# Vector engine schedule in `attend_edges`: `front`, which computes the gather columns, is issued earlier in the unit loop

A Trainium2 kernel in raw Bass, reviewed for correctness before it was run.

## The reference

~~~python
import numpy as np
import jax
import jax.numpy as jnp
def _softmax(x, axis=-1):
    return jax.nn.softmax(x, axis=axis)
def _gelu(x):
    return jax.nn.gelu(x, approximate=True)
def _silu(x):
    return jax.nn.silu(x)
def _sigmoid(x):
    return jax.nn.sigmoid(x)
def _layernorm(x, axis=-1, eps=1e-5):
    m = jnp.mean(x, axis=axis, keepdims=True)
    v = jnp.var(x, axis=axis, keepdims=True)
    return (x - m) / jnp.sqrt(v + eps)
def _scatter_add(tgt, idx, src, axis=0):
    return tgt.at[idx].add(src)
def _segment_sum(src, seg, n):
    return jax.ops.segment_sum(src, seg, n)
kernel_name = 'mk_adj_preln_d1_adj_512_c38185'
def setup_inputs(seed: int = 0):
    np.random.seed(seed)
    _w = jnp.asarray
    def _rec_inputs():
        import jax
        import jax.numpy as jnp
        _gk = jax.random.key(seed)
        x = -0.0005963 + 1.001 * jax.random.normal(jax.random.fold_in(_gk, 1), (6144, 512), jnp.float32)
        _w = (1.0 + jnp.arange(6144, dtype=jnp.float32)) ** -0.5
        _w = _w / _w.mean()
        _pij = jnp.clip(0.000651042 * _w[:, None] * _w[None, :], 0.0, 1.0)
        _a = jax.random.uniform(jax.random.fold_in(_gk, 2), (6144, 6144)) < _pij
        adj = _a.astype(jnp.int32)
        return x, adj
    x, adj = _rec_inputs()
    def _L0_gnn_setup():
        import jax, jax.numpy as jnp
        import numpy as np
        N = 6144
        IN_FEATS = 512
        OUT_FEATS = 64
        NHEADS = 8
        ALPHA = 0.2
        NEG_BIG = -9000000000000000.0
        key = jax.random.key(seed)
        k_x, k_adj, k_w, k_a1, k_a2 = jax.random.split(key, 5)
        x = jax.random.normal(k_x, (N, IN_FEATS), dtype=jnp.float32)
        adj = jax.random.randint(k_adj, (N, N), 0, 2, dtype=jnp.int32)
        gain = 1.414
        bw = gain * np.sqrt(6.0 / (IN_FEATS + OUT_FEATS))
        W = jax.random.uniform(k_w, (NHEADS, IN_FEATS, OUT_FEATS), jnp.float32, -bw, bw)
        ba = gain * np.sqrt(6.0 / (OUT_FEATS + 1))
        a1 = jax.random.uniform(k_a1, (NHEADS, OUT_FEATS), jnp.float32, -ba, ba)
        a2 = jax.random.uniform(k_a2, (NHEADS, OUT_FEATS), jnp.float32, -ba, ba)
        return {'x': x, 'adj': adj, 'W': W, 'a1': a1, 'a2': a2}
    _L0_gnn_all = _L0_gnn_setup()
    _L0_gnn_in = {k: v for k, v in _L0_gnn_all.items() if k in ('W', 'a1', 'a2', )}
    del _L0_gnn_all
    return {
        "x": x,
        "adj": adj,
        "L0_gnn_W": _L0_gnn_in["W"],
        "L0_gnn_a1": _L0_gnn_in["a1"],
        "L0_gnn_a2": _L0_gnn_in["a2"],
    }
def reference(x, adj, L0_gnn_W, L0_gnn_a1, L0_gnn_a2):
    import jax
    import jax.numpy as jnp
    def _L0_gnn_ref(x, adj, W, a1, a2):
        import jax, jax.numpy as jnp
        import numpy as np
        N = 6144
        IN_FEATS = 512
        OUT_FEATS = 64
        NHEADS = 8
        ALPHA = 0.2
        NEG_BIG = -9000000000000000.0
        h = jnp.einsum('ni,hif->hnf', x, W)
        s1 = jnp.einsum('hnf,hf->hn', h, a1)
        s2 = jnp.einsum('hnf,hf->hn', h, a2)
        scores = jax.nn.leaky_relu(s1[:, :, None] + s2[:, None, :], negative_slope=ALPHA)
        scores = jnp.where(adj[None] > 0, scores, NEG_BIG)
        att = jax.nn.softmax(scores, axis=-1)
        out = jnp.einsum('hnm,hmf->hnf', att, h)
        out = jnp.transpose(out, (1, 0, 2)).reshape(N, NHEADS * OUT_FEATS)
        return jax.nn.elu(out)
    h = jnp.maximum(_layernorm(x, axis=-1), 0.0)
    x = x + _L0_gnn_ref(h, adj, L0_gnn_W, L0_gnn_a1, L0_gnn_a2)
    return x
_drawn_inputs = setup_inputs
def setup_inputs(seed=0):
    import zlib
    import numpy as np
    out = dict(_drawn_inputs(seed))
    spreads = {}
    factors = {}
    for name, (base, spread) in spreads.items():
        noise = np.random.default_rng([zlib.crc32(name.encode()), seed]).standard_normal(out[name].shape)
        drawn = base * np.exp(spread * noise) if base else spread * noise
        out[name] = jnp.asarray(drawn.astype(out[name].dtype))
    for name, factor in factors.items():
        out[name] = (out[name] * factor).astype(out[name].dtype)
    return out
~~~

## The kernel before

This version passed the check below.

Parts that the change does not touch are left out, as marked.

~~~python
import concourse.bass as bass
from concourse import mybir
from contextlib import ExitStack
F32 = mybir.dt.float32
BF16 = mybir.dt.bfloat16
I32 = mybir.dt.int32
ALU = mybir.AluOpType
ACT = mybir.ActivationFunctionType
AX = mybir.AxisListType
P = 128
N = 6144
D = 512
H = 8
F = 64
HF = H * F
TILES = N // P
KC = D // P
TABLE = HF + H
EPS = 1e-5
ALPHA = 0.2
NEG_BIG = -9e15
FLAG_SPREAD = 60.0
STEP = 1 << 14
INFO = 2 + 2 * H
GROUP = 1024
GROUPS = N // GROUP
XB = 6
EARLY = 30
HALF = N // 2
COPY_TILES, COPY_ROWS = 2, 8
COPIED = tuple(range(0, 22, COPY_TILES))
KEPT = 4
PACK = 4
# ... lines 34 to 72 left out
VISITS = make_visits()
V = len(VISITS)
SLOTS = {"A": 40, "B": 24, "C": 16}
COUNT = {"A": 8, "B": 12, "C": 36}
FIRST = {"A": 0, "B": 8, "C": 20}
SEGMENTS = max(len(v.segments) for v in VISITS)
LAYOUTS = {1: even_shares(16), 2: even_shares(8), 12: even_shares(4)}
DIRECT = max(v.direct for v in VISITS)
WIDEST = 10
EARLY_VISITS = next(k for k, v in enumerate(VISITS) if v.tile >= EARLY)
EARLY_KINDS = (("A", 0, 8), ("B", 8, 20), ("C", 20, EARLY_VISITS))
# ... lines 84 to 105 left out
UNITS = make_units()
U = len(UNITS)
GROUPED = [u for u in UNITS if u.last]
BLOCKS = max(u.blocks for u in UNITS)
RESTS = max(u.rests for u in UNITS)
# ... lines 111 to 249 left out
def setup(nc, sb, x, adj, W, a1, a2):
    with ExitStack() as ctx:
        a_rows = ctx.enter_context(nc.sbuf_tensor("a_rows", [P, 2, H, F], F32))
        product = ctx.enter_context(nc.sbuf_tensor("product", [P, 2, 2, H, F], F32))
        w_loaded, a_loaded, ones_set = (ctx.enter_context(nc.semaphore(n)) for n in ("w_loaded", "a_loaded", "ones_set"))
        product_done, folded = (ctx.enter_context(nc.semaphore(n)) for n in ("product_done", "folded"))
# ... lines 256 to 337 left out
def project_and_scan(nc, sb, x, adj, table, out):
    x_rows, x_loaded = sb["x_rows"], sb["x_loaded"]
    HB = 3
# ... lines 341 to 353 left out
    with ExitStack() as ctx:
        def buf(name, shape, dtype=F32):
            return ctx.enter_context(nc.sbuf_tensor(name, shape, dtype))
        def psum(name, shape):
            return ctx.enter_context(nc.psum_tensor(name, shape, F32))
        def sem(name):
            return ctx.enter_context(nc.semaphore(name))
# ... lines 361 to 573 left out
def plan(nc, sb, table):
    E, kinds = EARLY_VISITS, EARLY_KINDS
    with ExitStack() as ctx:
        def buf(name, shape, dtype=F32):
            return ctx.enter_context(nc.sbuf_tensor(name, shape, dtype))
        def sem(name):
            return ctx.enter_context(nc.semaphore(name))
# ... lines 581 to 585 left out
        psA = ctx.enter_context(nc.psum_tensor("psA", [P, 512], F32))
        psB = ctx.enter_context(nc.psum_tensor("psB", [P, 512], F32))
        psC = ctx.enter_context(nc.psum_tensor("psC2", [P, 512], F32))
        psD = ctx.enter_context(nc.psum_tensor("psD2", [P, 512], F32))
# ... lines 590 to 679 left out
def attend_edges(nc, sb, x, adj, table, out):
    AHEAD, TURNS, RING, LOW = 3, 4, 36, HF // 2
    late = next(u for u, w in enumerate(UNITS) if w.tile >= EARLY)
    COUNTED = late - 6
# ... lines 684 to 689 left out
    E = next(k for k, v in enumerate(VISITS) if v.tile >= EARLY)
# ... lines 691 to 701 left out
    with ExitStack() as ctx:
        def buf(name, shape, dtype=F32):
            return ctx.enter_context(nc.sbuf_tensor(name, shape, dtype))
        def psum(name, shape):
            return ctx.enter_context(nc.psum_tensor(name, shape, F32))
        def sem(name):
            return ctx.enter_context(nc.semaphore(name))
# ... lines 709 to 826 left out
            def facts_out(u):
                if u >= U:
                    return
                w = UNITS[u]
                if u >= AHEAD:
                    act.wait_ge(shifted, u - AHEAD + 1)
                s, p0 = w.slots, VISITS[w.parts[0]].place
                own_rows = sb["info" + w.kind][:, p0:p0 + w.n, s + 2:s + INFO].unsqueeze(2).to_broadcast([P, w.n, w.direct, 2 * H])
                nc.scalar.activation(by_part(sides[:, u % AHEAD, 0:w.directs], w), own_rows, ACT.Copy)
                act.wait_ge(looked_up, u + 1)
                nc.scalar.activation(looked(facts[:, u % AHEAD], w, 2), looked(psC, w)[:, :, 0:s + 2], ACT.Copy).then_inc(facts_done, 1)
                nc.scalar.activation(sides[:, u % AHEAD, w.directs:w.blocks], looked(psC, w)[:, :, s + 2:s + INFO], ACT.Copy).then_inc(sides_done, 1)
            def grow(g):
                w, o = GROUPED[g], g % 4
                act.wait_ge(agg_done, g + 1)
                if g >= 4:
                    act.wait_ge(laid[o] if lies_in_output(GROUPED[g - 4]) else stored[o], out_written(g - 4))
                nc.scalar.activation(result[:, o, 0:w.tiles], agg[:, g % 2, 0:w.tiles], ACT.Relu, scale=-1.0).then_inc(below_done, 1)
                act.wait_ge(below_done, g + 1)
                nc.scalar.activation(result[:, o, 0:w.tiles], result[:, o, 0:w.tiles], ACT.Exp, scale=-1.0).then_inc(grown_done, 1)
            def store(u):
                if u < 0 or not UNITS[u].last or lies_in_output(UNITS[u]) or kept(UNITS[u]):
                    return
                g, w = UNITS[u].group, UNITS[u]
                act.wait_ge(x_added[g % 4], out_written(g))
                act.dma_start(ot[:, w.tile:w.tile + w.tiles], result[:, g % 4, 0:w.tiles]).then_inc(stored[g % 4], 16)
            act.wait_ge(made, 1)
            square(0)
            square(1)
            facts_out(0)
            square(2)
            facts_out(1)
            square(3)
            facts_out(2)
            for item, r in zip(act_items, act_round):
                if r < 0:
                    pack(nc, act, sb, *item)
            for u, w in enumerate(UNITS):
                due = [item for item, r in zip(act_items, act_round) if r == u]
                act.wait_ge(shifted, u + 1)
                nc.scalar.activation(psW[:, 0:w.blocks], score[:, 2, 0:w.blocks], ACT.Exp).then_inc(weights, 1)
                nc.scalar.activation(nodes[:, node_at[u]:node_at[u] + w.blocks, HF:TABLE], score[:, 2, 0:w.blocks], ACT.Exp).then_inc(weights_kept, 1)
                facts_out(u + 3)
                square(u + 4)
                for item in due[:1]:
                    pack(nc, act, sb, *item)
                if u >= 1 and UNITS[u - 1].last:
                    grow(UNITS[u - 1].group)
                for item in due[1:]:
                    pack(nc, act, sb, *item)
                store(u - 4)
            grow(UNITS[U - 1].group)
            for u in range(U - 4, U):
                store(u)
        @block.vector
        def _(dve):
            dve.wait_ge(made, 2)
            def own(u):
                if u >= U:
                    return
                w = UNITS[u]
                for i, v in enumerate(w.parts):
                    span = slice(i * w.rest * P, (i + 1) * w.rest * P)
                    dve.wait_ge(squared, owned[u] + i + 1)
                    nc.vector.tensor_scalar(owner[:, u % 2, span], owner[:, u % 2, span], sb["half_sq"][:, v:v + 1],
                                            None, ALU.is_lt).then_inc(owners, 1)
            def front(u):
                if u >= U:
                    return
                w = UNITS[u]
                s, q = w.slots, w.rests
                rows = looked(facts[:, u % AHEAD], w, 2)
                pick = chosen[:, 0:q * s].rearrange("p (q s) -> p q s", s=s)
                dve.wait_ge(facts_done, u + 1)
                nc.vector.tensor_tensor(slot[:, 0:q].rearrange("p (a r) -> p a r", a=w.n),
                                        list_no[:, 0:w.rest].unsqueeze(1).to_broadcast([P, w.n, w.rest]),
                                        rows[:, :, s].rearrange("p (a r) -> p a r", a=w.n), ALU.subtract).then_inc(front_step, 1)
                dve.wait_ge(front_step, 3 * u + 1)
                nc.vector.tensor_tensor(pick, edge_no[:, 0:s].unsqueeze(1).to_broadcast([P, q, s]),
                                        slot[:, 0:q].unsqueeze(2).to_broadcast([P, q, s]), ALU.is_equal).then_inc(front_step, 1)
                dve.wait_ge(front_step, 3 * u + 2)
                nc.vector.tensor_tensor(pick, pick, rows[:, :, 0:s], ALU.mult).then_inc(front_step, 1)
                dve.wait_ge(front_step, 3 * u + 3)
                if u >= AHEAD:
                    dve.wait_ge(gathered[u % AHEAD], landed(u - AHEAD))
                with nc.allow_low_precision(reason="whole numbers, of which one at most is not zero"):
                    nc.vector.tensor_reduce(column[:, u % AHEAD, 0:q], pick, AX.X, ALU.add).then_inc(columns, 1)
            def turn(u):
                if u >= U:
                    return
                w = UNITS[u]
                q, s = w.rests, w.slots
                if u >= TURNS:
                    dve.wait_ge(summed, u - TURNS + 1)
                dve.wait_ge(facts_done, u + 1)
                nc.vector.tensor_tensor(to_row[:, u % TURNS, 0:q], edge_no[:, 1:P + 1].unsqueeze(1).to_broadcast([P, q, P]),
                                        looked(facts[:, u % AHEAD], w, 2)[:, :, s + 1:s + 2].to_broadcast([P, q, P]),
                                        ALU.is_equal).then_inc(turned, 1)
            def score_edges(u):
                w = UNITS[u]
                k, b, n0 = u % AHEAD, w.blocks, node_at[u]
                dve.wait_ge(gathered[k], landed(u))
                dve.wait_ge(sides_done, u + 1)
                nc.vector.tensor_tensor(score[:, 0, 0:b], nodes[:, n0:n0 + b, HF:TABLE], sides[:, k, 0:b, 0:H], ALU.add).then_inc(added_s, 1)
                dve.wait_ge(added_s, u + 1)
                nc.vector.scalar_tensor_tensor(score[:, 1, 0:b], score[:, 0, 0:b], ALPHA, score[:, 0, 0:b],
                                               ALU.mult, ALU.max).then_inc(leaky, 1)
                dve.wait_ge(leaky, u + 1)
                if u >= 1:
                    dve.wait_ge(weights_kept, u)
                nc.vector.tensor_tensor(score[:, 2, 0:b], score[:, 1, 0:b], sides[:, k, 0:b, H:2 * H], ALU.subtract).then_inc(shifted, 1)
            def weigh(u):
                w = UNITS[u]
                n0 = node_at[u]
                dve.wait_ge(weights, u + 1)
                for lo, hi in ((0, w.directs), (w.directs, w.blocks)):
                    rows = by_head(nodes[:, n0 + lo:n0 + hi, 0:HF])
                    nc.vector.tensor_tensor(rows, rows, psW[:, lo:hi].unsqueeze(3).to_broadcast([P, hi - lo, H, F]),
                                            ALU.mult).then_inc(weighted, 1)
            def normalise(g):
                w, u = group_of(g)
                o = g % 2
                dve.wait_ge(summed, u + 1)
                nc.vector.reciprocal(recip[:, 0:w.tiles], psP[:, o, 1:1 + w.tiles, LOW:TABLE - LOW]).then_inc(recips, 1)
                dve.wait_ge(recips, g + 1)
                if g >= 2:
                    dve.wait_ge(bent, g - 1)
                for k, sums in enumerate((psP[:, o, 0, 0:w.tiles * LOW].rearrange("p (a d) -> p a d", a=w.tiles), psP[:, o, 1:1 + w.tiles, 0:LOW])):
                    ins = nc.vector.tensor_tensor(by_half(agg[:, o, 0:w.tiles, k * LOW:(k + 1) * LOW]), by_half(sums),
                                                  recip[:, 0:w.tiles, k * H // 2:(k + 1) * H // 2].unsqueeze(3)
                                                  .to_broadcast([P, w.tiles, H // 2, F]), ALU.mult)
                ins.then_inc(agg_done, 1)
            def finish(g):
                w, o = GROUPED[g], g % 4
                dve.wait_ge(grown_done, g + 1)
                ins = nc.vector.scalar_tensor_tensor(result[:, o, 0:w.tiles], result[:, o, 0:w.tiles], -1.0, agg[:, g % 2, 0:w.tiles],
                                                     ALU.add, ALU.max)
                if not kept(w):
                    ins.then_inc(bent, 1)
                    return
                ins.then_inc(bare, 1)
                first = w.tile - (TILES - KEPT)
                dve.wait_ge(x_here, 16)
                dve.wait_ge(bare, 1 + sum(kept(v) for v in GROUPED[:g]))
                nc.vector.tensor_tensor(result[:, o, 0:w.tiles], result[:, o, 0:w.tiles], x_kept[:, first:first + w.tiles],
                                        ALU.add).then_inc(bent, 1)
            steps = [0]
            def did(ins):
                steps[0] += 1
                ins.then_inc(late_step, 1)
            def settle():
                dve.wait_ge(late_step, steps[0])
            def count_late():
                info, s, flags = sb["infoC"], SLOTS["C"], sb["flags"]
                dve.wait_ge(sb["cut_step"], cut_count(TILES))
                dve.wait_ge(sb["checked"], 2 * TILES)
                dve.wait_ge(late_cleared, 1)
                did(nc.vector.tensor_scalar(used[:], info[:, E0:E0 + LV, 0:s], 0.0, None, ALU.is_gt))
                for v0, v1 in runs(E, V, lambda v: v.direct):
                    d = VISITS[v0].direct
                    did(nc.vector.tensor_copy(rising[:, v0 - E:v1 - E, 0:d], info[:, v0 - FIRST["C"]:v1 - FIRST["C"], 0:d]))
                settle()
                did(nc.vector.tensor_reduce(degree[:], used[:], AX.X, ALU.add))
                did(nc.vector.tensor_reduce(late_sums[:], sb["sums"][:, EARLY:TILES], AX.X, ALU.add))
                settle()
                did(nc.vector.tensor_scalar(late_sums[:], late_sums[:], -64.0 * N, None, ALU.add))
                did(nc.vector.tensor_tensor(listed[:], degree[:], sb["taken"][:, E:V], ALU.subtract))
                did(nc.vector.tensor_scalar(empty[:], degree[:], 0.0, None, ALU.is_equal))
                settle()
                nc.vector.tensor_scalar(listed[:], listed[:], 0.0, None, ALU.max).then_inc(late_counted, 1)
                did(nc.vector.scalar_tensor_tensor(rising[:, :, 0:1], empty[:].unsqueeze(2), float(N + 1), rising[:, :, 0:1],
                                                   ALU.mult, ALU.add))
                did(nc.vector.scalar_tensor_tensor(flags[:, EARLY:TILES], degree[:], 17.0, late_sums[:],
                                                   ALU.mult, ALU.not_equal))
                dve.wait_ge(late_counted, 1)
                did(nc.vector.tensor_scalar(half[:], listed[:], 0.5, None, ALU.mult))
                settle()
                did(nc.vector.tensor_copy(sb["column"][:, E:V], rising[:]))
                did(nc.vector.tensor_tensor(sb["half_sq"][:, E:V], half[:], half[:], ALU.mult))
            def place_late():
                info, s, flags = sb["infoC"], SLOTS["C"], sb["flags"]
                settle()
                dve.wait_ge(late_placed, 1)
                did(nc.vector.scalar_tensor_tensor(sb["neg_centre"][:, E:V], psC[:, 0:LV], 1.0, half[:], ALU.mult, ALU.add))
                did(nc.vector.tensor_tensor(info[:, E0:E0 + LV, s:s + 1], psC[:, 0:LV].unsqueeze(2),
                                            sb["taken"][:, E:V].unsqueeze(2), ALU.subtract))
                for v0, v1 in runs(E, V, lambda v: v.rest):
                    did(nc.vector.tensor_scalar(flags[:, TILES + v0:TILES + v1], psC[:, LV + v0 - E:LV + v1 - E],
                                                float(P * VISITS[v0].rest), None, ALU.is_gt))
                settle()
                nc.vector.tensor_scalar(sb["neg_centre"][:, E:V], sb["neg_centre"][:, E:V], -1.0, 0.5,
                                        ALU.mult, ALU.add).then_inc(late_planned, 1)
                nc.vector.tensor_reduce(worst[:], flags[:], AX.X, ALU.max).then_inc(worst_ready, 1)
            own(0)
            own(1)
            front(0)
            turn(0)
            own(2)
            front(1)
            turn(1)
            for u in range(U):
                front(u + 2)
                score_edges(u)
                own(u + 3)
                if u >= 2 and UNITS[u - 2].last:
                    finish(UNITS[u - 2].group)
                weigh(u)
                turn(u + 2)
                if u >= 1 and UNITS[u - 1].last:
                    normalise(UNITS[u - 1].group)
                for (t, n), r in zip(dve_items, dve_round):
                    if r == u:
                        scan_step(nc, dve, sb, t, n, EARLY)
                if u == COUNTED:
                    rank_last(nc, dve, sb, TILES - 1)
                    count_late()
                if u == COUNTED + 1:
                    place_late()
            finish(UNITS[U - 2].group)
            normalise(UNITS[U - 1].group)
            finish(UNITS[U - 1].group)
            dve.wait_ge(worst_summed, 1)
            nc.vector.tensor_scalar(flag_f[:], psC[0:1, 0:1], 0.0, None, ALU.is_gt).then_inc(late_step, 1)
            dve.wait_ge(late_step, steps[0] + 1)
            nc.vector.tensor_copy(sb["flag"][:], flag_f[:]).then_inc(late_step, 1)
        @block.tensor
        def _(pe):
            def look_up(u):
                if u >= U:
                    return
                w = UNITS[u]
                pe.wait_ge(owners, owned[u + 1])
                if u >= 1:
                    pe.wait_ge(sides_done, u)
                if u > COUNTED + 3:
                    pe.wait_ge(late_planned, 1)
                rows = looked(psC, w)
                for i, v in enumerate(w.parts):
                    for q in range(i * w.rest, (i + 1) * w.rest):
                        mm = nc.tensor.matmul(rows[:, q], owner[:, u % 2, q * P:(q + 1) * P], sb["info" + w.kind][:, VISITS[v].place],
                                              start=True, stop=True)
                mm.then_inc(looked_up, 1)
            def sum_rows(u):
                w, o, n0 = UNITS[u], UNITS[u].group % 2, node_at[u]
                if w.first and w.group >= 2:
                    pe.wait_ge(agg_done, w.group - 1)
                for i in range(w.n):
                    to, opens, ends = (0, w.first and i == 0, w.last and i == w.n - 1) if w.tiles < w.n else (i, w.first, w.last)
                    pe.wait_ge(weighted, 2 * u + 1)
                    pe.wait_ge(weights_kept, u + 1)
                    low, high = psP[:, o, 0, to * LOW:(to + 1) * LOW], psP[:, o, 1 + to, 0:TABLE - LOW]
                    for j in range(w.direct):
                        n, a = n0 + i * w.direct + j, opens and j == 0
                        nc.tensor.matmul(low, sb["ident"][:], nodes[:, n, 0:LOW], start=a, stop=False)
                        nc.tensor.matmul(high, sb["ident"][:], nodes[:, n, LOW:TABLE], start=a, stop=False)
                    pe.wait_ge(weighted, 2 * u + 2)
                    pe.wait_ge(turned, u + 1)
                    for j in range(w.rest):
                        r, z = i * w.rest + j, ends and j == w.rest - 1
                        n = n0 + w.directs + r
                        nc.tensor.matmul(low, to_row[:, u % TURNS, r], nodes[:, n, 0:LOW], start=False, stop=z)
                        mm = nc.tensor.matmul(high, to_row[:, u % TURNS, r], nodes[:, n, LOW:TABLE], start=False, stop=z)
                mm.then_inc(summed, 1)
            look_up(0)
            look_up(1)
            look_up(2)
            for u in range(U):
                look_up(u + 3)
                sum_rows(u)
                if u == COUNTED:
                    pe.wait_ge(late_counted, 1)
                    pe.wait_ge(sides_done, u + 4)
                    nc.tensor.matmul(psC[:, 0:LV], sb["earlier"][:], listed[:], start=True, stop=True)
                    nc.tensor.matmul(psC[:, LV:2 * LV], sb["ones"][:], listed[:], start=True, stop=True).then_inc(late_placed, 1)
            pe.wait_ge(worst_ready, 1)
            pe.wait_ge(sides_done, U)
            nc.tensor.matmul(psC[0:1, 0:1], worst[:], sb["ones"][:, 0:1], start=True, stop=True).then_inc(worst_summed, 1)
def lay_out_s2(nc, sb, s2_rows):
    BATCH = 4
    with ExitStack() as ctx:
        s2T = ctx.enter_context(nc.sbuf_tensor([H, N], F32))
        ps = ctx.enter_context(nc.psum_tensor([P, 2, 512], F32))
        transposed = ctx.enter_context(nc.semaphore())
        copied = ctx.enter_context(nc.semaphore())
        copied_odd = ctx.enter_context(nc.semaphore("copied_odd"))
        stored = ctx.enter_context(nc.semaphore())
        stored_too = ctx.enter_context(nc.semaphore("stored_too"))
        block = ctx.enter_context(nc.Block())
        @block.tensor
        def _(pe):
            for b in range(TILES // BATCH):
                if b >= 2:
                    pe.wait_ge(copied_odd if b % 2 else copied, b // 2)
                for j in range(BATCH):
                    mm = nc.tensor.transpose(ps[0:H, b % 2, j * P:(j + 1) * P], S2(sb)[:, b * BATCH + j], sb["ident"][:])
                mm.then_inc(transposed, 1)
        @block.vector
        def _(dve):
            for b in range(0, TILES // BATCH, 2):
                dve.wait_ge(transposed, b + 1)
                nc.vector.tensor_copy(s2T[:, b * 512:(b + 1) * 512], ps[0:H, 0]).then_inc(copied, 1)
        @block.scalar
        def _(act):
            for b in range(1, TILES // BATCH, 2):
                act.wait_ge(transposed, b + 1)
                nc.scalar.activation(s2T[:, b * 512:(b + 1) * 512], ps[0:H, 1], ACT.Copy).then_inc(copied_odd, 1)
        @block.sync
        def _(sp):
            sp.wait_ge(copied, TILES // BATCH // 2)
            sp.wait_ge(copied_odd, TILES // BATCH // 2)
            sp.dma_start(s2_rows[0:H // 2], s2T[0:H // 2]).then_inc(stored, 16)
            sp.wait_ge(stored, 16)
        @block.gpsimd
        def _(pool):
            pool.wait_ge(copied, TILES // BATCH // 2)
            pool.wait_ge(copied_odd, TILES // BATCH // 2)
            pool.dma_start(s2_rows[H // 2:H], s2T[H // 2:H]).then_inc(stored_too, 16)
            pool.wait_ge(stored_too, 16)
def dense_attention(nc, sb, x, adj, table, s2_rows, out):
    PAIR = 2
    PAIRS = H // PAIR
    BANKS = N // 512
    with ExitStack() as ctx:
        s2b = ctx.enter_context(nc.sbuf_tensor([P, PAIR, N], F32))
        h_pair = ctx.enter_context(nc.sbuf_tensor([P, TILES, PAIR * F], F32))
        adj_rows = ctx.enter_context(nc.sbuf_tensor([P, N], I32))
        barred = ctx.enter_context(nc.sbuf_tensor([P, N], F32))
        probs = ctx.enter_context(nc.sbuf_tensor([P, PAIR, N], F32))
        small = ctx.enter_context(nc.sbuf_tensor([P, PAIR, 4], F32))
        rowmax = ctx.enter_context(nc.sbuf_tensor([P, PAIR], F32))
        rowsum = ctx.enter_context(nc.sbuf_tensor([P, PAIR], F32))
        recip = ctx.enter_context(nc.sbuf_tensor([P, PAIR], F32))
        probsT = ctx.enter_context(nc.sbuf_tensor([P, 2, 512], F32))
        x_part = ctx.enter_context(nc.sbuf_tensor([P, PAIR * F], F32))
        fin = ctx.enter_context(nc.sbuf_tensor([P, 4, PAIR * F], F32))
        psT = ctx.enter_context(nc.psum_tensor([P, 2, 512], F32))
        psO = ctx.enter_context(nc.psum_tensor([P, 2, 512], F32))
        sem = lambda name: ctx.enter_context(nc.semaphore(name))
        pair_loaded, adj_loaded, x_loaded = sem("pair_loaded"), sem("adj_loaded"), sem("x_loaded")
        barred_done, scores_done = sem("barred_done"), sem("scores_done")
        max_part, max_done = sem("max_part"), sem("max_done")
        leaky_done, probs_done = sem("leaky_done"), sem("probs_done")
        transposed, probsT_done, summed_bank = sem("transposed"), sem("probsT_done"), sem("summed_bank")
        fin_part, fin_neg, fin_exp, fin_done = sem("fin_part"), sem("fin_neg"), sem("fin_exp"), sem("fin_done")
        stored = sem("stored")
        block = ctx.enter_context(nc.Block())
        adjt = adj.rearrange("(t p) n -> t p n", p=P)
        @block.sync
        def _(sp):
            sp.sem_inc(stored, 16)
            with sp.Fori(0, PAIRS) as g:
                sp.wait_ge(fin_done, g * TILES + 1)
                for u in range(PAIR):
                    sp.dma_start(s2b[:, u], broadcast_rows(s2_rows[bass.ds(g * PAIR + u, 1)][0])).then_inc(pair_loaded, 16)
                sp.dma_start(h_pair[:], table[1:N + 1].rearrange("(t p) d -> p t d", p=P)[:, :, bass.ds(g * PAIR * F, PAIR * F)]
                             ).then_inc(pair_loaded, 16)
                with sp.Fori(0, TILES) as t:
                    step = g * TILES + t
                    sp.wait_ge(barred_done, step + 1)
                    sp.dma_start(adj_rows[:], adjt[bass.ds(t, 1)][0]).then_inc(adj_loaded, 16)
                    sp.wait_ge(fin_done, step + 1)
                    sp.dma_start(x_part[:], x.rearrange("(t p) d -> t p d", p=P)[bass.ds(t, 1)][0][:, bass.ds(g * PAIR * F, PAIR * F)]
                                 ).then_inc(x_loaded, 16)
                    sp.wait_ge(fin_done, step + 2)
                    sp.dma_start(out.rearrange("(t p) d -> t p d", p=P)[bass.ds(t, 1)][0][:, bass.ds(g * PAIR * F, PAIR * F)],
                                 fin[:, 3]).then_inc(stored, 16)
            sp.wait_ge(stored, 16 * PAIRS * TILES + 16)
        @block.vector
        def _(dve):
            for ahead in (fin_done, barred_done, scores_done, fin_neg):
                dve.sem_inc(ahead, 1)
            with dve.Fori(0, PAIRS) as g:
                with dve.Fori(0, TILES) as t:
                    step = g * TILES + t
                    dve.wait_ge(pair_loaded, 48 * g + 48)
                    dve.wait_ge(adj_loaded, 16 * step + 16)
                    dve.wait_ge(scores_done, 2 * step + 1)
                    nc.vector.tensor_scalar(barred[:], adj_rows[:], 0.0, NEG_BIG, ALU.is_le, ALU.mult).then_inc(barred_done, 1)
                    dve.wait_ge(barred_done, step + 2)
                    dve.wait_ge(summed_bank, 2 * BANKS * step + 1)
                    for u in range(PAIR):
                        s1 = S1(sb)[:, bass.ds(t, 1), bass.ds(g * PAIR + u, 1)].rearrange("p a b -> p (a b)")
                        nc.vector.scalar_tensor_tensor(probs[:, u], barred[:], s1, s2b[:, u], ALU.add, ALU.add).then_inc(scores_done, 1)
                        dve.wait_ge(scores_done, 2 * step + u + 2)
                        nc.vector.scalar_tensor_tensor(probs[:, u], probs[:, u], ALPHA, probs[:, u],
                                                       ALU.mult, ALU.max).then_inc(leaky_done, 1)
                        dve.wait_ge(leaky_done, 2 * step + u + 1)
                        nc.vector.tensor_reduce(small[:, u, 0:1], probs[:, u], AX.X, ALU.max).then_inc(max_part, 1)
                        dve.wait_ge(max_part, 2 * step + u + 1)
                        nc.vector.tensor_scalar(rowmax[:, u:u + 1], small[:, u, 0:1], -1.0, None, ALU.mult).then_inc(max_done, 1)
                    for u in range(PAIR):
                        for b in range(BANKS):
                            k = 2 * BANKS * step + u * BANKS + b
                            dve.wait_ge(transposed, k + 1)
                            if u * BANKS + b >= 2:
                                dve.wait_ge(summed_bank, k)
                            nc.vector.tensor_copy(probsT[:, b % 2], psT[:, b % 2]).then_inc(probsT_done, 1)
                    dve.wait_ge(probs_done, 2 * step + 2)
                    nc.vector.reciprocal(recip[:], rowsum[:]).then_inc(fin_part, 1)
                    dve.wait_ge(summed_bank, 2 * BANKS * step + 2 * BANKS + 1)
                    dve.wait_ge(fin_part, 3 * step + 1)
                    dve.wait_ge(stored, 16 * step + 16)
                    for u in range(PAIR):
                        nc.vector.tensor_scalar(fin[:, 0, u * F:(u + 1) * F], psO[:, u, 0:F], recip[:, u:u + 1], None,
                                                ALU.mult).then_inc(fin_part, 1)
                    dve.wait_ge(fin_part, 3 * step + 3)
                    nc.vector.tensor_scalar(fin[:, 1], fin[:, 0], 0.0, None, ALU.min).then_inc(fin_neg, 1)
                    dve.wait_ge(x_loaded, 16 * step + 16)
                    nc.vector.scalar_tensor_tensor(fin[:, 3], fin[:, 0], 0.0, x_part[:], ALU.max, ALU.add).then_inc(fin_neg, 1)
# ... lines 1236 to 1281 left out
def build(nc, x, adj, W, a1, a2, out):
    table = nc.dram_tensor("table", (N + 2, TABLE), F32).ap()
    s2_rows = nc.dram_tensor("s2_rows", (H, N), F32).ap()
    with ExitStack() as ctx:
        def buf(name, shape, dtype=F32):
            return ctx.enter_context(nc.sbuf_tensor(name, shape, dtype))
# ... lines 1288 to 1290 left out
        with ExitStack() as edges:
            def tmp(name, shape, dtype=F32):
                sb[name] = edges.enter_context(nc.sbuf_tensor(name, shape, dtype))
# ... lines 1294 to 1316 left out
            for name in ("keyed", "best_found", "searched", "checked", "cands_ready", "cut_step", "rose"):
                sb[name] = edges.enter_context(nc.semaphore(name))
            sb["copied"] = edges.enter_context(nc.semaphore("nodes_copied"))
            sb["adj_loaded"] = [edges.enter_context(nc.semaphore(f"adj_loaded{u}")) for u in range(6)]
            with ExitStack() as scan:
                for name, shape, dtype in (("W", [P, KC, HF], F32), ("Wa", [P, KC, 2 * H], F32), ("x_rows", [P, XB, D], F32),
                                           ("digits", [P, N], F32), ("node_sum", [P, HF], F32), ("adj_rows3", [P, HALF], I32),
                                           ("adj_rows4", [P, HALF], I32), ("adj_rows5", [P, HALF], I32)):
                    sb[name] = scan.enter_context(nc.sbuf_tensor("sb_" + name, shape, dtype))
                sb["adj_rows"] = [sb[f"adj_rows{k}"] for k in range(6)]
                sb["x_loaded"] = [scan.enter_context(nc.semaphore(f"x_loaded{u}")) for u in range(XB)]
                for kind, v0, v1 in EARLY_KINDS:
                    sb["used" + kind] = scan.enter_context(nc.sbuf_tensor("used" + kind, [P, v1 - v0, SLOTS[kind]], F32))
                for name, shape in (("degree", [P, EARLY_VISITS]), ("listed", [P, EARLY_VISITS]), ("empty", [P, EARLY_VISITS]),
                                    ("rising_col", [P, EARLY_VISITS, DIRECT]), ("in_slots", [P, EARLY]), ("in_rows", [P, EARLY])):
                    sb[name] = scan.enter_context(nc.sbuf_tensor(name, shape, F32))
# ... lines 1333 to 1340 left out
_INS = ['x', 'adj', 'L0_gnn_W', 'L0_gnn_a1', 'L0_gnn_a2']
_OUTS = [((6144, 512), 'float32')]
def kernel(**inputs):
# ... lines 1344 to 1349 left out
    for name in _INS:
        a = _np.ascontiguousarray(inputs[name])
        arrays[f"in_{name}_dram"] = a
        args.append(nc.dram_tensor(f"in_{name}_dram", a.shape, _mybir.dt.from_np(a.dtype), kind="ExternalInput").ap())
    for i, (shape, dtype) in enumerate(_OUTS):
        dt = _mybir.dt.from_np(_np.dtype(dtype))
        args.append(nc.dram_tensor(f"out_{i}_dram", shape, dt, kind="ExternalOutput").ap())
# ... lines 1357 to 1361 left out
~~~

## The change

The change lets the Vector engine produce a unit's gather columns sooner, so that the gathers have more time to land before `score_edges` needs them. `front(2)` joins the prologue, and each trip now issues `front(u + 3)` straight after `turn(u + 2)` instead of opening with `front(u + 2)`. The columns for the next trip are then ready before the group normalisation, the interleaved scan steps and the late planning work. The buffers, semaphores and other engines' programs stay as they are.

~~~diff
--- before.py
+++ after.py
@@ -1023,16 +1023,17 @@
             turn(0)
             own(2)
             front(1)
             turn(1)
+            front(2)
             for u in range(U):
-                front(u + 2)
                 score_edges(u)
                 own(u + 3)
                 if u >= 2 and UNITS[u - 2].last:
                     finish(UNITS[u - 2].group)
                 weigh(u)
                 turn(u + 2)
+                front(u + 3)
                 if u >= 1 and UNITS[u - 1].last:
                     normalise(UNITS[u - 1].group)
                 for (t, n), r in zip(dve_items, dve_round):
                     if r == u:
~~~

## The check

The check is the build for the chip, then a run in the instruction-level simulator with its race detector on. The run must end, and the outputs must be finite and agree with the reference within bounds. The ways it can end:

A. it passes
B. a data race: two accesses to the same memory (SBUF, PSUM or DRAM) that nothing orders, a PSUM bank conflict among them
C. a semaphore race: a wait that different increments can meet, or an increment or clear that is not ordered with a wait and can change what the wait sees
D. deadlock or hang: instructions wait on each other for ever, whether the build finds the cycle, the simulator stops, or the run times out
E. NaN or inf turns up in an output or on the way
F. wrong values: finite, but they differ from the reference by more than the check allows
G. a read of memory that was never written or still holds another tile's data, or an access out of bounds
H. the build refuses the kernel: no space, an operand or instruction that the hardware rules do not allow, or a check of the builder such as low-precision accumulation
I. the chip stops the program with an error

## The review, before the run

**What moves.** `front(k)` used to open trip k-2. It now sits near the end of trip k-3. On the Vector queue it therefore passes only what lies between those points: `normalise`, the `scan_step` items, `rank_last`/`count_late` and `place_late`. The prologue `front(2)` lands in the same queue position as before, since it used to be the first call of trip 0.

**Buffers.**
- `column[:, u % AHEAD]`: `front(u + 3)` waits `gathered[u % AHEAD]` for `landed(u)`. `score_edges(u)` has already waited for that value in the same trip. Safe.
- `facts[:, u % AHEAD]`: `facts_out(u + 3)` overwrites it after `act.wait_ge(shifted, u + 1)`. `front(u)` and `turn(u)` both precede `score_edges(u)` on the Vector queue. Safe.
- `slot` and `chosen`: the fronts stay in ascending order with a full trip between them in the loop. The `front_step` values 3u+1 to 3u+3 still match. Safe.
- `to_row`, `score`, `owner` and `psP`: their instructions are not reordered against each other. Safe.

**Ordinary trip.** `front(u + 3)` needs `facts_done` >= u+4.
- That comes from `facts_out(u + 3)` in ScalarE trip u, which needs `shifted` >= u+1 and `looked_up` >= u+4.
- `score_edges(u)` and `own(u + 3)` are both ahead of `front(u + 3)`, so TensorE's `look_up(u + 3)` has its owners.
- `sum_rows(u - 1)` may wait for `agg_done` of a group two back. That group was normalised by Vector trip u-2 at the latest.
- `grow` in ScalarE trip u-1 needs the `normalise` of Vector trip u-1, which is already issued.
- An ordinary trip closes, provided the ScalarE `pack` items of trips up to u-1 need no later Vector scan step. Those lines are not shown.

**Late planning trips.** These deserve the least trust. `look_up` contains `if u > COUNTED + 3: pe.wait_ge(late_planned, 1)`. The wait protects `psC`: the two matmuls that raise `late_placed` put their results there, and `place_late` must read them before the next look-up overwrites them. `late_planned` is incremented only inside `place_late`, which Vector runs under `if u == COUNTED + 1`, at the end of that trip.

Trip u = COUNTED passes. `front(COUNTED + 3)` needs `look_up(COUNTED + 3)`, and COUNTED+3 is not greater than COUNTED+3, so there is no `late_planned` wait. `count_late` then runs, `late_counted` rises, and TensorE issues the two matmuls.

Trip u = COUNTED + 1 does not:
1. Vector reaches `front(COUNTED + 4)` and waits `facts_done` >= COUNTED+5.
2. ScalarE can give that increment only in `facts_out(COUNTED + 4)`, after `act.wait_ge(looked_up, COUNTED + 5)`.
3. TensorE's `look_up(COUNTED + 4)` meets the condition, so it waits `late_planned` >= 1.
4. `late_planned` comes from `place_late()`, queued on Vector behind the blocked `front(COUNTED + 4)`.

This is a closed cycle of Vector, ScalarE, TensorE and back to Vector. No other instruction shown increments `late_planned`, `looked_up` or `facts_done`.

Before the change, `front(COUNTED + 4)` opened trip COUNTED+2, just after `place_late`, so the wait was always met.

The early return `if u >= U` does not rescue it. `COUNTED = late - 6`, so the unit is `late - 2`, which is below U because `late` is itself a unit index. COUNTED must be a real trip, since the late visits are planned there and the earlier version passed.

**Other letters.** No shape, dtype, allocation or arithmetic changes, so build refusal and numeric faults have little footing. The semaphore increments keep their counts and producers. The values up to the stall match the earlier version, so the stop should come before any output comparison.

**Chances.** A 3, B 1, C 1, D 93, E 0, F 1, G 0, H 1, I 0.

Forecast: D

## The result

The version deadlocked.

~~~text
DeadlockException: Deadlock detected!
simulate(): machine quiescent with 20 timeline(s) still parked — deadlock:
  core 0 I-5485: parked on SemWait { wait: SyncWait { sync_type: semaphore, id: 176, ant_name: Some("columns"), wait_mode: sem_ge_imm, wait_value: Some(23), wait_reg: None }, receive_overhead_ns: 8 }
  core 0 I-5810: parked on SemWait { wait: SyncWait { sync_type: semaphore, id: 189, ant_name: Some("bent"), wait_mode: sem_ge_imm, wait_value: Some(28), wait_reg: None }, receive_overhead_ns: 0 }
  core 0 I-6261: parked on SemWait { wait: SyncWait { sync_type: semaphore, id: 172, ant_name: Some("looked_up"), wait_mode: sem_ge_imm, wait_value: Some(23), wait_reg: None }, receive_overhead_ns: 8 }
  core 0 I-6262: parked on DeviceAcquire { device: Engine { engine: Activation, component: WAIT_STAGE }, role: OTHER, parts: DeviceParts { mask: 65535, mode: 0 } }
  core 0 I-6264: parked on DeviceAcquire { device: Engine { engine: Activation, component: WAIT_STAGE }, role: OTHER, parts: DeviceParts { mask: 65535, mode: 0 } }
  core 0 I-6265: parked on DeviceAcquire { device: Engine { engine: Activation, component: WAIT_STAGE }, role: OTHER, parts: DeviceParts { mask: 65535, mode: 0 } }
  core 0 I-6267: parked on DeviceAcquire { device: Engine { engine: Activation, component: WAIT_STAGE }, role: OTHER, parts: DeviceParts { mask: 65535, mode: 0 } }
  core 0 I-7705: parked on SemWait { wait: SyncWait { sync_type: semaphore, id: 173, ant_name: Some("facts_done"), wait_mode: sem_ge_imm, wait_value: Some(23), wait_reg: None }, receive_overhead_ns: 7 }
  core 0 I-7707: parked on DeviceAcquire { device: Engine { engine: DVE, component: WAIT_STAGE }, role: OTHER, parts: DeviceParts { mask: 65535, mode: 0 } }
  core 0 I-7709: parked on DeviceAcquire { device: Engine { engine: DVE, component: WAIT_STAGE }, role: OTHER, parts: DeviceParts { mask: 65535, mode: 0 } }
  core 0 I-7711: parked on DeviceAcquire { device: Engine { engine: DVE, component: WAIT_STAGE }, role: OTHER, parts: DeviceParts { mask: 65535, mode: 0 } }
  core 0 I-8719: parked on DeviceAcquire { device: Engine { engine: PE, component: WAIT_STAGE }, role: OTHER, parts: DeviceParts { mask: 65535, mode: 0 } }
  core 0 I-8719: parked on SemWait { wait: SyncWait { sync_type: semaphore, id: 193, ant_name: Some("late_planned"), wait_mode: sem_ge_imm, wait_value: Some(1), wait_reg: None }, receive_overhead_ns: 29 }
  core 0 I-8720: parked on DeviceAcquire { device: Engine { engine: PE, component: WAIT_STAGE }, role: OTHER, parts: DeviceParts { mask: 65535, mode: 0 } }
[cut]
~~~

## The repair

A later version passed the same check. Against the failing version:

~~~diff
--- before.py
+++ after.py
@@ -1021,34 +1021,34 @@
             own(1)
             front(0)
             turn(0)
             own(2)
             front(1)
             turn(1)
             front(2)
             for u in range(U):
                 score_edges(u)
+                if u == COUNTED + 1:
+                    place_late()
                 own(u + 3)
                 if u >= 2 and UNITS[u - 2].last:
                     finish(UNITS[u - 2].group)
                 weigh(u)
                 turn(u + 2)
                 front(u + 3)
                 if u >= 1 and UNITS[u - 1].last:
                     normalise(UNITS[u - 1].group)
                 for (t, n), r in zip(dve_items, dve_round):
                     if r == u:
                         scan_step(nc, dve, sb, t, n, EARLY)
                 if u == COUNTED:
                     rank_last(nc, dve, sb, TILES - 1)
                     count_late()
-                if u == COUNTED + 1:
-                    place_late()
             finish(UNITS[U - 2].group)
             normalise(UNITS[U - 1].group)
             finish(UNITS[U - 1].group)
             dve.wait_ge(worst_summed, 1)
             nc.vector.tensor_scalar(flag_f[:], psC[0:1, 0:1], 0.0, None, ALU.is_gt).then_inc(late_step, 1)
             dve.wait_ge(late_step, steps[0] + 1)
             nc.vector.tensor_copy(sb["flag"][:], flag_f[:]).then_inc(late_step, 1)
         @block.tensor
         def _(pe):
~~~

## Which parts matter

Each of these was run through the same check:

- only the part of the repair at lines 1030 to 1030 (from `own(u + 3)`) of the failing version: failed with a data race ("PsumBankConflict: PSUM bank conflict (core 0): DVE READ(psC) and the earlier Activation READ(psC) both use PSUM bank 0, partitions 0-31, and nothing orders them: the earlier instruction is Activation instruction #557 and engine DVE is only synchronized with Activation instructions through #556. Two engines may not access one 2048-byte PSUM bank within the same 32-partition quadrant at the same time, reads included and whether or not their bytes overlap (here partitions 0-127 on Activation and 0-127 on DVE): the bank is one single-ported RAM per partition")
- only the part of the repair at lines 1044 to 1045 (from `if u == COUNTED + 1:`) of the failing version: deadlocked, as before

## Why

**Fault.** On the Vector queue, `front(u + 3)` now stands before `place_late()` within a trip. In trip COUNTED + 1 that front depends, through two other engines, on the `place_late()` behind it.

**Numbers.** TensorE is parked on `late_planned` >= 1. The wait stands in `look_up` under `if u > COUNTED + 3`, so the first unit to meet it is COUNTED + 4. The parked `looked_up` wait asks for 23, which in `facts_out` is `u + 1` for unit 22. No look-up of unit 22 has completed, so the parked look-up is unit 22, and COUNTED is 18.

**Who holds whom, in code order, all in trip 19 (COUNTED + 1):**
1. Vector issues `score_edges(19)`, `own(22)`, `weigh(19)` and `turn(21)`, then `front(22)`. That front waits `facts_done` >= 23, the value in the message. `turn(22)` asks for the same value, but it stands in trip 20, behind this front.
2. ScalarE calls `facts_out(22)` as `facts_out(u + 3)`. Its `shifted` wait asks for 20, which `score_edges(19)` supplies. It then parks on `looked_up` >= 23, ahead of the copy that increments `facts_done`.
3. TensorE calls `look_up(22)` as `look_up(u + 3)`. The owners from `own(22)` are already issued. It parks on `late_planned` >= 1, ahead of the matmuls that increment `looked_up`.
4. The only increment of `late_planned` in the printed code is in `place_late()`. That call stands on the Vector queue at the end of trip 19, behind `front(22)`.

The cycle is Vector, ScalarE, TensorE, Vector. Before the change, `front(22)` opened trip 20, just after `place_late()`.

The waits on `columns` >= 23 and `bent` >= 28 follow from this. `columns` gets its increment 23 from `front(22)`, and `bent` comes from `finish`, which runs on the blocked Vector queue. The instructions parked on these two are in lines left out.

**Repair.** `place_late()` moves to just after `score_edges(u)` in the same trip, so it precedes `front(u + 3)`. Its own wait, `late_placed` >= 1, can be met there. TensorE raises it in trip 18 after `sum_rows(18)`, `late_counted` and `sides_done` >= 22, and none of these needs a later Vector instruction.

This cures the fault. `place_late()` still calls `settle()` after its reads of `psC` and before it increments `late_planned`. `look_up(22)` therefore still cannot overwrite `psC` too early.

**Both parts are needed.**
- With the deletion alone, the run deadlocked. In that version no printed line calls `place_late()`, so `late_planned` stays 0.
- With the insertion alone, `place_late()` is called twice and the deadlock gives way to a PSUM bank conflict. The second call reads `psC` after `front(22)`, when `look_up(22)` has been let through.
- The `facts_done` wait in `front(22)` orders Vector after the first ScalarE read of `psC` in `facts_out(22)`, not after the second read, which increments `sides_done`. That fits the message, which says Vector is synchronized through #556 and conflicts with #557. The mapping of these numbers to lines is inferred.

**Not settled.** Any other place between the trip's start and `front(u + 3)` might serve as well, as might keeping `front` late for this one trip (not run). The report is cut, so the other parked timelines are unseen.

## On a chip

Yes, by the code a chip would hang in the same way: three engines' in-order instruction streams wait on each other's semaphores, and no printed instruction outside the cycle increments them. The Trainium skill, "Debugging Trainium Hangs", names an unsatisfiable set of semaphore waits as a cause of kernel hangs; no run on a chip is shown.

## The review in hindsight

The review was right, and the report confirms its chain wait by wait: `facts_done` 23, `looked_up` 23 and `late_planned` 1.

The step that decided it was listing what the moved call passes on its own queue ("`normalise`, the `scan_step` items, `rank_last`/`count_late` and `place_late`") and asking whether `front` depends on any of those through another engine. It then tested the boundary of `u > COUNTED + 3` for two neighbouring trips. Trip COUNTED was found safe because COUNTED + 3 does not meet the condition, and trip COUNTED + 1 was found to close the cycle.

It also checked that `if u >= U` could not skip the blocked call. The printed lines show no real flaw in the argument.

## What to carry to other kernels

When a call that waits is moved earlier in one engine's queue, list every increment it now stands in front of, and follow its wait through the other engines to see whether it leads back to one of them. Include increments that happen in a single trip only, and test the condition that guards the matching wait at its exact boundary. When a one-time step is moved to restore the order, remove the old call as well: here a second call read a PSUM bank that had already been given to the next use, and the check reported a bank conflict.
